# A change to a kernel

A Trainium2 kernel in raw Bass. Each change is traced through the code before it is run; then its result is given, and at the end why.

## The inputs

From the reference program:

~~~python
kernel_name = 'mk_xattn_ffn_d4_seqx_r8_a8e6a6'
~~~

The reference program's inputs, by name, type and shape:

~~~text
x: float32 [4, 512, 128]
ctx_1024: float32 [4, 77, 128]
mask_1xSxS2_ff0: float32 [1, 512, 77]
mask_BxSxS2_bk0: bool [4, 512, 77]
L0_xattn_fm_w: float32 [8, 8]
L0_xattn_fm_b: float32 [8]
L0_xattn_fc_w: float32 [128, 256]
L0_xattn_fc_b: float32 [128]
L0_ffn_Wg: float32 [128, 8]
L0_ffn_Ws1: float32 [128, 256]
L0_ffn_Ws3: float32 [128, 256]
L0_ffn_Ws2: float32 [256, 128]
L0_ffn_We1: float32 [8, 128, 256]
L0_ffn_We3: float32 [8, 128, 256]
L0_ffn_We2: float32 [8, 256, 128]
L1_xattn_Wq: float32 [128, 128]
L1_xattn_bq: float32 [128]
L1_xattn_Wk: float32 [128, 128]
L1_xattn_bk: float32 [128]
L1_xattn_Wv: float32 [128, 128]
L1_xattn_bv: float32 [128]
L1_xattn_Wo: float32 [128, 128]
L1_xattn_bo: float32 [128]
L1_ffn_gate_w: float32 [8, 128]
L1_ffn_gate_b: float32 [8]
L1_ffn_w1: float32 [8, 128, 512]
L1_ffn_b1: float32 [8, 512]
L1_ffn_w2: float32 [8, 512, 128]
L1_ffn_b2: float32 [8, 128]
L2_xattn_kernel_q: float32 [1, 1, 128, 128]
L2_xattn_kernel_k: float32 [1, 1, 128, 128]
L2_xattn_kernel_v: float32 [1, 1, 128, 128]
L2_xattn_bias_q: float32 [128]
L2_xattn_bias_k: float32 [128]
L2_xattn_bias_v: float32 [128]
L2_ffn_W1: float32 [512, 128]
L2_ffn_b1: float32 [512]
L2_ffn_W2: float32 [128, 512]
L2_ffn_b2: float32 [128]
L2_ffn_scale: float32 []
L3_xattn_Wq: float32 [128, 128]
L3_xattn_Wkv: float32 [128, 256]
L3_xattn_Wproj: float32 [128, 128]
L3_xattn_bproj: float32 [128]
L3_ffn_ln1_g: float32 [128]
L3_ffn_ln1_b: float32 [128]
L3_ffn_ln2_g: float32 [128]
L3_ffn_ln2_b: float32 [128]
L3_ffn_wq: float32 [128, 128]
L3_ffn_bq: float32 [128]
L3_ffn_wk: float32 [128, 128]
L3_ffn_bk: float32 [128]
L3_ffn_wv: float32 [128, 128]
L3_ffn_bv: float32 [128]
L3_ffn_wo: float32 [128, 128]
L3_ffn_bo: float32 [128]
L3_ffn_gate_w: float32 [128, 8]
L3_ffn_gate_b: float32 [8]
L3_ffn_w1: float32 [8, 128, 512]
L3_ffn_b1: float32 [8, 512]
L3_ffn_w2: float32 [8, 512, 128]
L3_ffn_b2: float32 [8, 128]
~~~

## The kernel

This version passes the check below. Parts that the changes do not touch are left out, as marked.

~~~python
from contextlib import ExitStack
from itertools import islice
import numpy as np
import concourse.bass as bass
from concourse import mybir
F32 = mybir.dt.float32
F32R = mybir.dt.float32r
BF16 = mybir.dt.bfloat16
U8 = mybir.dt.uint8
I32 = mybir.dt.int32
ALU = mybir.AluOpType
ACT = mybir.ActivationFunctionType
AX = mybir.AxisListType.X
NB, S, D, NK, NH = 4, 512, 128, 77, 16
NKP = NK + 1
CK = NB * NKP
# ... lines 17 to 44 left out
    def wait_ge(self, sem, value):
        if value and self.met.get(sem.name, 0) < value:
            self.met[sem.name] = value
            self.e.wait_ge(sem, value)
# ... lines 49 to 56 left out
class Banks:
# ... lines 58 to 62 left out
    def only(self, places, paired=False):
# ... lines 64 to 68 left out
    def take_at(self, k, signal, *key):
        free = self.ends.get(k)
        self.ends[k] = (signal, key)
        self.place[signal, key] = k
        return free[0].at(*free[1]) if free else (None, 0)
    def take(self, signal, *key):
# ... lines 75 to 78 left out
        return k, self.take_at(k, signal, *key)
    def take_pair(self, signal, *key):
        k = [k for k in self.order if k ^ 1 in self.order][0] & 6
        self.order = [x for x in self.order if x & 6 != k] + [k, k + 1]
        frees = [self.take_at(k + n, signal, *key) for n in (1, 0)]
        return k, frees
    def of(self, signal, *key):
        return self.place.get((signal, key), 0)
# ... lines 87 to 114 left out
def program(nc, A, out):
    with ExitStack() as ctx:
# ... lines 117 to 122 left out
        def mm(e, o, l, r, first=True, last=True):
            return e.matmul(o, l, r, start=first, stop=last, skip_group_check=True)
        PS = ctx.enter_context(nc.psum_tensor("PS", [128, 8, 512], F32))
        X = sb("X", NB * 512)
# ... lines 127 to 143 left out
        HT = sb("HT", 2 * 512)
# ... lines 145 to 149 left out
        ident = sb("ident", 128)
# ... lines 151 to 180 left out
        Hv = [Ht[:, 0:512], Ht[:, 512:1024], None]
        HTv = [HT[:, 0:512], HT[:, 512:1024]]
# ... lines 183 to 260 left out
        class Att:
            def __init__(self, vd, scale, wq, wk, wv, wo, bq, bk, bv, n0, ready, expo=False, mask=False):
                self.vd, self.scale, self.nq = vd, scale, vd // 8
                self.wq, self.wk, self.wv, self.wo, self.bq, self.bk, self.bv = wq, wk, wv, wo, bq, bk, bv
# ... lines 265 to 277 left out
        class Self:
            vd, scale, ready = 8, r8, "l3s"
            wq, wk, wv, wo = w4[:, 0:128], w4[:, 128:256], w4[:, 256:384], one(w4[:, 384:512])
# ... lines 281 to 312 left out
        turned, projected, raw, mxT = signal("turned"), signal("projected"), signal("raw"), signal("mxT")
# ... lines 314 to 317 left out
        hT, qact, kact, kcA, expd, xone = signal("hT"), signal("qact"), signal("kact"), signal("kcA"), signal("expd"), signal("xone")
# ... lines 319 to 322 left out
        rmax, mtc, vprep, otc, den_, onorm, resid = (signal("rmax"), signal("mtc"), signal("vprep"), signal("otc"), signal("den"),
                                                     signal("onorm"), signal("resid"))
# ... lines 325 to 328 left out
        banks = Banks(range(8))
# ... lines 330 to 340 left out
        def h_free(i):
# ... lines 342 to 351 left out
            return projected.at(j, att[kind].nq - 1)
# ... lines 353 to 362 left out
            return finT.at(23, 3) if s >= 2 else scored.at(22, 3, 3)
        def ks_free(s):
            return scored.at("s", s - 3, 3, 1) if s >= 3 else scored.at(23, 3, 3)
        def half(j):
            return slice(64 * (j // 2), 64 * (j // 2) + 64)
        before = {2: 0, 3: 1, 8: 2, 9: 3, 10: 8, 11: 9, 20: 10, 21: 11, 22: 20, 23: 21}
        def mx_free(key):
            return mxT.at(before[key[0]]) if key[0] in before else init.at("mxc")
        def rt_free(key):
            if key[0] == "r":
                return route_.at("p0", 1, "slot", 2 + key[1]) if key[1] < 2 else route_.at("r", key[1] - 2, "w")
            if key[0] == "r3":
                return onorm.at(22 + key[1], 3) if key[1] < 2 else route_.at("p3", 0, "slot", key[1] - 2)
            i = key[0]
            if i < 8:
                return route_.at("p0", 0, "slot", i - 6) if i >= 6 else (None, 0)
            return route_.at("r", i - 18, "w") if i < 22 else onorm.at(i - 2, 3)
        def ot_free(key):
            if key[0] == "s":
                return finT.at(*(("s", key[1] // 4) if key[1] >= 0 else (22,)), 3)
            i = key[0]
            if i in before:
                return e0.at("d", 2 * NT0 - 1) if i == 8 else q0o[1][1].all() if i == 9 else finT.at(before[i], 3)
            return ld["zero0"].all() if i == 0 else xl[3].all() if i == 20 else (None, 0)
        def oc_free(key):
            if key[0] == "s":
                return outp.at(*(("s", key[1] - 1) if key[1] else (23,)))
            i = key[0]
            return vprep.at("l0", 3) if i == 0 else capU.at(7, 3) if i == 20 else outp.at(3 if i == 8 else i - 1)
        def tensor(e, w):
            def turn(i):
                k, free = banks.take(hT, i)
                w.wait_ge(*free)
                w.wait_ge(*normed.at(i))
                w.wait_ge(*ld["c"].all())
                H = H0[units[i][1]] if units[i][0] == "l0f" else Hv[i % 2]
                for t in range(4):
                    m = e.transpose(PS[:, k, 128 * t:128 * t + 128], H[:, 128 * t:128 * t + 128], ident[:, :])
                m.then_inc(*turned(i))
                banks.hold(k)
                yield
                banks.free(k)
                yield
            def norm(i):
                return none()
            def prepare(a):
                w.wait_ge(*ld[a.ready].all())
                w.wait_ge(*ld["ctx"].all())
                if a.expo:
                    w.wait_ge(*init.at("blk"))
                for c in range(a.nq):
                    k, free = banks.take(kact, a.n0, c)
                    w.wait_ge(*free)
                    mm(e, PS[:, k, 0:CK], a.wk[:, c, :], CT[:, :]).then_inc(*kproj(a.n0, c))
                    banks.hold(k)
                    yield
                    banks.free(k)
                yield
                n = NH * a.vd
                if a.expo:
                    w.wait_ge(*init.at("wvp"))
                for b in range(NB):
                    k, free = banks.take(vprep, a.ready, b)
                    w.wait_ge(*free)
                    mm(e, PS[0:NK, k, 0:n], CT[:, NKP * b:NKP * b + NK], a.wv).then_inc(*vproj(a.ready, b))
                    banks.hold(k)
                    yield
                    banks.free(k)
            def front(i):
                kind, b = units[i]
                if kind == "l2x":
                    yield from turn(i)
                    yield from l2x_front(i)
                elif kind == "l2f":
                    yield from turn(i)
                    yield from l2f_front(i)
                else:
                    yield from cross_front(i)
# ... lines 441 to 458 stand in the diff
                a, Q = att[kind], queries_at(i)
                rn = 4 // a.nq
                w.wait_ge(*kcA.at(a.n0, a.nq - 1))
                w.wait_ge(*kcD.at(a.n0, a.nq - 1))
                w.wait_ge(*qact.at(i, a.nq - 1))
                for t in range(4):
                    for c in range(a.nq):
                        for j in range(4):
                            if c == 0:
                                w.wait_ge(*banks.take_at(j, rmax, i, t))
                            m = mm(e, PS[:, j, 308 // a.nq * c:308 // a.nq * (c + 1)], Q[32 * j:32 * j + 32, c, 128 * t:128 * t + 128],
                                   a.km[32 * j:32 * j + 32, b, rn * c:rn * c + rn, :], True, not a.mask)
                    if a.mask:
                        w.wait_ge(*masks.at("l3x"))
                        for j in range(4):
                            m = mm(e, PS[:, j, 0:308], mkb[0:NK, 512 * b + 128 * t:512 * b + 128 * t + 128], negI[0:NK, 0:308], False, True)
                    m.then_inc(*raw(i, t))
                    yield
                w.wait_ge(*banks.take_at(3, mtc, i))
                w.wait_ge(*rmax.at(i, "all"))
                for t in range(4):
                    m = e.transpose(PS[:, 3, 128 * t:128 * t + 128], MXc[i % 2][:, t, :].bitcast(F32), ident[:, :])
                m.then_inc(*mxT(i))
                yield
            def back(i):
                kind, b = units[i]
                if kind == "l2x":
                    yield from l2x_back(i)
                elif kind == "l2f":
                    yield from l2f_back(i)
                else:
                    yield from cross_back(i)
            def values(i, r):
                a, b = att[units[i][0]], units[i][1]
                w.wait_ge(*banks.take_at(0, otc, i, r))
                w.wait_ge(*vprep.at(a.ready, 3))
                if a.expo:
                    w.wait_ge(*vact.at(3))
                w.wait_ge(*expd.at(i, r, 3))
                for j in range(4):
                    m = mm(e, PS[32 * j:32 * j + 32, 0, :], vall[0:NK, b, 4 * r + j, :], slot[aslots.of(weighed, i, r, j)][0:NK, :])
                m.then_inc(*weighed(i, r))
                for j in range(4):
                    weighed.also(i, r, j)
            def cross_back(i):
                kind, b = units[i]
                a, Q = att[kind], queries_at(i)
                w.wait_ge(*mtc.at(i))
                w.wait_ge(*init.at("sel"))
                for r in range(4):
                    for j in range(4):
                        w.wait_ge(*banks.take_at(4 + j, expd, i, r, j))
                        mm(e, PS[0:NK, 4 + j, :], a.km[32 * j:32 * j + 32, b, r, :], Q[32 * j:32 * j + 32, r * a.nq // 4, :], True, False)
                    for j in range(4):
                        m = mm(e, PS[0:NK, 4 + j, :], SEL[32 * j:32 * j + 32, r, 0:NK], MTc[i % 2][32 * j:32 * j + 32, :], False, not a.mask)
                        if not a.mask:
                            m.then_inc(*scored(i, r, j))
                    if a.mask:
                        for j in range(4):
                            m = mm(e, PS[0:NK, 4 + j, :], negI[0:NK, 0:NK], mkb[0:NK, 512 * b:512 * b + 512], False, True)
                            m.then_inc(*scored(i, r, j))
                    yield
                    if r:
                        values(i, r - 1)
                        yield
            def finish(a, key, fixed):
                nc2 = NH * a.vd // 128
                for j in range(4):
                    k, free = (2 + j % 2, banks.take_at(2 + j % 2, onorm, *key, j)) if fixed else banks.take(onorm, *key, j)
                    w.wait_ge(*free)
                    w.wait_ge(*(ots if key[0] == "s" else otc).at(*key, 3))
                    for hg in range(4):
                        m = e.transpose(PS[:, k, 128 * hg:128 * hg + 128], outputs_at(key, hg)[:, 128 * j:128 * j + 128], ident[:, :])
                    m.then_inc(*finT(*key, j))
                    yield
                for c in range(nc2):
                    k, free = (2 + c, banks.take_at(2 + c, oc, *key, c)) if fixed else banks.take(oc, *key, c)
                    w.wait_ge(*free)
                    for j in range(4):
                        w.wait_ge(*onorm.at(*key, j))
                        m = e.transpose(PS[:, k, 128 * j:128 * j + 128], ON[:, 256 * j + 128 * c:256 * j + 128 * c + 128], ident[:, :])
                    m.then_inc(*finN(*key, c))
                    yield
                k, free = (2, banks.take_at(2, resid, *key)) if fixed else banks.take(resid, *key)
# ... lines 543 to 556 left out
            def gate(b):
# ... lines 558 to 561 left out
                w.wait_ge(*hT.at(i))
                w.wait_ge(*ld["c2"].all())
                for t in range(4):
                    m = mm(e, PS[:, k, 8 * t:8 * t + 8], HTv[i % 2][:, 128 * t:128 * t + 128], gates[:, 0:8])
# ... lines 566 to 574 left out
                R = rt[:, 512 * (i % 2):512 * (i % 2) + 448]
# ... lines 576 to 581 left out
            def shared(b):
                i = 4 + b
                w.wait_ge(*ld["l0f"].all())
                for c in range(2):
                    for u in range(2):
                        k, free = banks.take(*((glu, i, c) if u else (silu, i, c)))
                        w.wait_ge(*free)
                        w.wait_ge(*hT.at(i))
                        mm(e, PS[:, k, :], W13[:, 8, 256 * u + 128 * c:256 * u + 128 * c + 128], HTv[i % 2]).then_inc(*up0(i, c, u))
# ... lines 591 to 612 left out
            def experts0():
                reg = {}
                def turn0(q):
# ... lines 616 to 619 left out
                    for t in range(n):
                        m = e.transpose(PS[:, k, 128 * t:128 * t + 128], raws0[q % 2][:, 128 * t:128 * t + 128], ident[:, :])
# ... lines 622 to 635 left out
                def middle(i):
# ... lines 637 to 639 left out
                    for c in range(2):
                        m = e.transpose(PS[:, k, 128 * c:128 * c + 128], hid0[i % 3][:, 128 * c:128 * c + 128], ident[:, :])
                    m.then_inc(*e0("m", i))
                    yield
                def down(i):
                    q, t = tiles0[i]
                    k = 6 + q % 2
                    if t == 0:
                        w.wait_ge(*banks.take_at(k, d0e if q % 2 else a0e, "o", q))
# ... lines 649 to 657 left out
            def route(b):
# ... lines 659 to 662 left out
                for t in range(4):
                    m = e.transpose(PS[:, k, 128 * t:128 * t + 128], row1[b % 2][:, t, 0:128], ident[:, :])
# ... lines 665 to 678 left out
                R = rt[:, 512 * (b % 2):512 * (b % 2) + 512]
# ... lines 680 to 682 left out
            def capacity():
                w.wait_ge(*ld["l1f"].all())
                def turn1(x):
# ... lines 686 to 688 left out
                    for n, (s, c) in enumerate(CP):
                        m = e.transpose(PS[:, k, s:s + c], raws1[x % R1][0:c, n, 0:128], ident[0:c, 0:c])
# ... lines 691 to 729 left out
            def l2x_front(i):
                k, free = banks.take(act2, i, "q")
                w.wait_ge(*free)
                w.wait_ge(*hT.at(i))
                mm(e, PS[:, k, :], S2v[:, 0:128], HTv[i % 2]).then_inc(*pe2(i, "q"))
                yield
            def l2x_back(i):
# ... lines 737 to 747 left out
                P = slot[aslots.of(pe2, i, "o")]
                for t in range(4):
                    m = mm(e, PS[:, k, 128 * t:128 * t + 128], P[0:NK, 128 * t:128 * t + 128], VP[0:NK, 128 * b:128 * b + 128])
# ... lines 751 to 771 left out
            def l2f_back(i):
                par = i % 2
                w1, w2 = W1x[:, 512 * par:512 * par + 512], W2x[:, 512 * par:512 * par + 512]
                for c in range(4):
                    k, free = banks.take(act2, i, "up", c)
                    w.wait_ge(*free)
                    w.wait_ge(*hT.at(i))
                    w.wait_ge(*dve2.at(i, "w1"))
                    mm(e, PS[:, k, :], w1[:, 128 * c:128 * c + 128], HTv[par]).then_inc(*pe2(i, "up", c))
# ... lines 781 to 795 left out
            def self_norms(b):
                par = b % 2
                yield from idle(8)
                k, free = banks.take(hT, "s", b)
                w.wait_ge(*free)
                w.wait_ge(*normed.at("s", b))
                for t in range(4):
                    m = e.transpose(PS[:, k, 128 * t:128 * t + 128], Hv[par][:, 128 * t:128 * t + 128], ident[:, :])
# ... lines 804 to 810 left out
                w.wait_ge(*hT.at("s", b))
                w.wait_ge(*ld["l3s"].all())
                for c in range(4):
                    m = mm(e, PS[:, k, 128 * c:128 * c + 128], HTv[par][:, 128 * c:128 * c + 128], a4.wv)
# ... lines 815 to 818 left out
                for n, wt in enumerate((a4.wq, a4.wk)):
                    k, free = banks.take(qsplit, "n", b, n)
                    w.wait_ge(*free)
                    mm(e, PS[:, k, :], wt, HTv[par]).then_inc(*projected("n", b, n))
                    yield
            def first(s):
                b, g = s // 4, s % 4
                w.wait_ge(*pinit.at("sel"))
                for n, (N, done) in enumerate(((QN[b % 2], qact), (KNv[b % 2], kact))):
# ... lines 828 to 831 left out
                    mm(e, PS[:, k, :], SELm[:, 2 * n + 1, g, :], N[1], False, True).then_inc(*(kproj if n else projected)("s", s))
                    yield from idle(3 if n else 2)
            def second(s):
                Q, K = QS[s % 3], KS[s % 3]
                w.wait_ge(*qact.at("s", s))
# ... lines 837 to 846 left out
            def maxima(s):
# ... lines 848 to 850 left out
                e.transpose(PS[0:16, k, 0:128], MXs[s % 2].bitcast(F32), ident[:, :]).then_inc(*mxT("s", s))
# ... lines 852 to 864 left out
            def fourth(s):
                b, g, par = s // 4, s % 4, s // 4 % 2
                vv = V4[par].rearrange("p (c h k) -> p c h k", c=4, h=16)
                w.wait_ge(*banks.take_at(7, ots, "s", b, g))
# ... lines 869 to 884 left out
            def route3(b):
# ... lines 886 to 889 left out
                for t in range(4):
                    m = e.transpose(PS[:, k, 128 * t:128 * t + 128], row3[b % 2][:, t, 0:128], ident[:, :])
# ... lines 892 to 906 left out
                R = rt[:, 512 * (b % 2):512 * (b % 2) + 512]
# ... lines 908 to 917 left out
                for t in range(4):
                    m = e.transpose(PS[0:8, k, 128 * t:128 * t + 128], R[:, 112 + 8 + 8 * t:112 + 16 + 8 * t], ident[:, :])
# ... lines 920 to 943 left out
            def experts3():
                reg = {}
                w.wait_ge(*ld["l3f"].all())
                def turn3(q):
# ... lines 948 to 950 left out
                    for t in range(quads3[q][2]):
                        m = e.transpose(PS[:, k, 128 * t:128 * t + 128], raws3[q % 4][:, t, 0:128], ident[:, :])
# ... lines 953 to 966 left out
                def middle(i):
# ... lines 968 to 970 left out
                    for c in range(4):
                        m = e.transpose(PS[:, k, 128 * c:128 * c + 128], slot[i % 3][:, 128 * c:128 * c + 128], ident[:, :])
                    m.then_inc(*e3("m", i))
                    yield
                def down(i):
                    k, free = banks.take(resid, "out", i)
                    w.wait_ge(*free)
                    w.wait_ge(*(a3e if i % 2 else d3e).at("m", i))
                    for c in range(4):
                        m = mm(e, PS[:, k, 0:128], slot[3 + i % 3][:, 128 * c:128 * c + 128],
                               RA[:, bass.ds(reg[i] * 512 + (4096 + 128 * c), 128)], c == 0, c == 3)
                    m.then_inc(*e3("d", i))
                    yield
                yield from steps3(up, turn3, middle, down)
            def hook(name, places=()):
                if name == "banks":
                    banks.only(places)
                elif name == "self":
                    banks.only(range(7), True)
                elif name == "experts3":
                    banks.only(range(8))
            order(norm, ahead, front, back, tail, prepare, route, capacity, l2_prepare, self_norms, first, second, maxima, third, fourth, tail4,
                  route3, place3, experts3, gate, shared, place0, experts0, gather0, hook)
        def scalar(e, w):
            def turn(i):
                yield
                w.wait_ge(*turned.at(i))
                w.wait_ge(*h_free(i))
                e.activation(HTv[i % 2], PS[:, banks.of(hT, i), :], ACT.Copy).then_inc(*hT(i))
                yield
            def norm(i):
                return none()
            def prepare(a):
                for c in range(a.nq):
                    yield
                    P = PS[:, banks.of(kact, a.n0, c), 0:CK].rearrange("p (b k) -> p b k", b=4)
                    w.wait_ge(*kproj.at(a.n0, c))
                    if a.n0:
                        w.wait_ge(*kcA.at(a.n0 - 1, 0))
                        w.wait_ge(*kcD.at(a.n0 - 1, 0))
                    if a.expo:
                        w.wait_ge(*init.at("bq"))
                        e.activation(EK[c], P, ACT.Exp, bias=a.bk, scale=1.0).then_inc(*kact(a.n0, c))
                    elif a.bk is None:
                        e.activation(EK[c], P, ACT.Copy).then_inc(*kact(a.n0, c))
                    else:
                        w.wait_ge(*ld["cb"].all())
                        e.activation(EK[c], P, ACT.Identity, bias=a.bk, scale=1.0).then_inc(*kact(a.n0, c))
                    w.wait_ge(*kact.at(a.n0, c))
                    w.wait_ge(*ld["c"].all())
                    if a.n0 == 2:
                        w.wait_ge(*scored.at(3, 3, 3))
                    for r in range(1, 4 // a.nq, 2):
                        r += c * 4 // a.nq
                        m = e.activation(a.km[:, :, r, :], EK[c][:, :, 0:NK], ACT.Copy, scale=a.rows[r])
                    m.then_inc(*kcA(a.n0, c))
                yield
                for b in range(NB):
                    yield
                    if a.expo:
                        n = NH * a.vd
                        w.wait_ge(*vprep.at(a.ready, b))
                        E = slot[8 + b % 2]
                        e.activation(vall[0:NK, b, :, 0:a.vd], E[0:NK, 0:n].rearrange("p (h c) -> p h c", c=a.vd), ACT.Exp).then_inc(*vact(b))
            def front(i):
                kind, b = units[i]
                if kind not in att:
                    yield from turn(i)
                if kind == "l2x":
                    yield
                    w.wait_ge(*pe2.at(i, "q"))
                    w.wait_ge(*(pe2.at(i - 2, "s") if i >= 14 else capD.at(7)))
                    e.activation(QP[:, 512 * (i % 2):512 * (i % 2) + 512], PS[:, banks.of(act2, i, "q"), :], ACT.Relu,
                                 bias=cols[:, 10:11], scale=1.0).then_inc(*act2(i, "q"))
                elif kind == "l2f":
                    yield from idle(4)
                else:
                    yield from cross_front(i)
            def ahead(i):
                kind, b = units[i]
# ... lines 1051 to 1060 stand in the diff
                        w.wait_ge(*init.at("bq"))
                        e.activation(Q[:, c, :], P, ACT.Exp, bias=a.bq, scale=1.0).then_inc(*qact(i, c))
                    elif a.bq is None:
                        e.activation(Q[:, c, :], P, ACT.Copy).then_inc(*qact(i, c))
                    else:
                        w.wait_ge(*ld["cb"].all())
                        e.activation(Q[:, c, :], P, ACT.Identity, bias=a.bq, scale=1.0).then_inc(*qact(i, c))
                    yield
            def cross_front(i):
                a = att[units[i][0]]
                yield from idle(4)
                if a.mask:
                    w.wait_ge(*rmax.at(i, "all"))
                    w.wait_ge(*rt_free((i,)))
                    X1 = rt[:, 512 * (i % 2):512 * (i % 2) + 64].rearrange("p (t r i) -> p t i r", t=4, r=4)
                    for s in range(4):
                        m = e.activation(X1[:, s], MXc[i % 2][:, s, :].rearrange("p (i c) -> p i c", i=4)[:, :, 0:4].bitcast(F32), ACT.Exp,
                                         bias=0.0, scale=-a.scale)
                    m.then_inc(*xone(i))
                yield
            def back(i):
                kind, b = units[i]
                if kind == "l2x":
                    yield
                    s, free = aslots.take(pe2, i, "o")
                    w.wait_ge(*free)
                    w.wait_ge(*pe2.at(i, "s"))
                    e.activation(slot[s][0:NK, :], PS[0:NK, banks.of(act2, i, "s"), :], ACT.Relu, bias=0.0,
                                 scale=1.0 / float(np.sqrt(np.float32(128)))).then_inc(*act2(i, "s"))
                    yield from idle(2)
                elif kind == "l2f":
                    for c in range(4):
                        s, free = aslots.take(pe2, i, "down", c)
                        w.wait_ge(*free)
                        w.wait_ge(*pe2.at(i, "up", c))
                        e.activation(slot[s], PS[:, banks.of(act2, i, "up", c), :], ACT.Gelu, bias=cols[:, 13 + c:14 + c],
                                     scale=1.0).then_inc(*act2(i, "up", c))
                        yield
                    yield
                else:
                    yield from cross_back(i)
            def cross_back(i):
                a = att[units[i][0]]
                for r in range(4):
                    for j in range(4):
                        s, free = aslots.take(weighed, i, r, j)
                        w.wait_ge(*free)
                        w.wait_ge(*scored.at(i, r, j))
                        e.activation(slot[s][0:NK, :], PS[0:NK, 4 + j, :], ACT.Exp, bias=0.0, scale=a.scale).then_inc(*expd(i, r, j))
                    yield
                    if r:
                        yield
            def finish(a, key):
                nc2 = NH * a.vd // 128
                yield from idle(4)
                for c in range(nc2):
                    w.wait_ge(*finN.at(*key, c))
                    w.wait_ge(*oc_free(key))
                    e.activation(OC[:, 512 * c:512 * c + 512], PS[:, banks.of(oc, *key, c), :], ACT.Copy).then_inc(*oc(*key, c))
                    yield
                yield
            def tail(i):
                kind, b = units[i]
                if kind in att:
                    yield
                    yield from finish(att[kind], (i,))
            def gate(b):
                i = 4 + b
                yield from turn(i)
                yield from idle(14)
                gv = rt[:, 512 * (i % 2) + 384:512 * (i % 2) + 392]
                w.wait_ge(*route_.at(i, 15))
                e.activation(gv, gv, ACT.Exp, bias=0.0, scale=-1.0).then_inc(*aroute(i))
                yield
                yield
            def shared(b):
                i = 4 + b
                for c in range(2):
                    s, free = aslots.take(down0, i, c)
# ... lines 1140 to 1146 left out
            def experts0():
                def turn0(q):
# ... lines 1149 to 1152 left out
                    e.activation(xts0[q % 2][:, 0:128 * n], PS[:, banks.of(a0e, "x", q), 0:128 * n], ACT.Copy).then_inc(*a0e("x", q))
# ... lines 1154 to 1158 left out
                def middle(i):
                    if i % 2:
                        w.wait_ge(*e0.at("m", i))
                        w.wait_ge(*(e0.at("d", i - 3) if i >= 3 else finT.at(2, 3)))
                        e.activation(hidT0[i % 3], PS[:, banks.of(a0e, "m", i), 0:256], ACT.Copy).then_inc(*a0e("m", i))
                    yield
                def down(i):
# ... lines 1166 to 1168 left out
                    if t == n - 1 and q % 2 == 0:
                        w.wait_ge(*e0.at("d", i))
                        w.wait_ge(*o0_free(q))
                        e.activation(res0[q % 2][:, 0:128 * n], PS[:, 6, 0:128 * n], ACT.Copy).then_inc(*a0e("o", q))
# ... lines 1173 to 1175 left out
            def route(b):
# ... lines 1177 to 1179 left out
                e.activation(T1, PS[:, banks.of(aroute, b, "T"), :], ACT.Copy).then_inc(*aroute(b, "T"))
# ... lines 1181 to 1185 left out
            def capacity():
                def up(x):
                    for c in range(4):
                        if c % 2 == 0:
                            P = slot[(4 * x + c) % 8]
# ... lines 1191 to 1193 left out
                            e.activation(P[:, 0:CAP], PS[:, banks.of(capA, "m", x, c), 0:CAP], ACT.Relu,
# ... lines 1195 to 1211 left out
            def self_norms(b):
                yield from idle(9)
                w.wait_ge(*turned.at("s", b))
                w.wait_ge(*(projected.at("n", b - 2, 1) if b >= 2 else projected.at(22 + b, 0)))
                w.wait_ge(*ld["cb"].all())
                e.activation(HTv[b % 2], PS[:, banks.of(hT, "s", b), :], ACT.Identity, bias=cols[:, 26:27],
                             scale=cols[:, 25:26]).then_inc(*hT("s", b))
                yield from idle(2)
                for n, (N, bias_) in enumerate(((QN[b % 2], a4.bq), (KNv[b % 2], a4.bk))):
                    w.wait_ge(*projected.at("n", b, n))
# ... lines 1222 to 1224 left out
                    elif b >= 2:
                        w.wait_ge(*(kproj if n else projected).at("s", 4 * b - 5))
                    e.activation(N[0], PS[:, banks.of(qsplit, "n", b, n), :], ACT.Identity, bias=bias_, scale=1.0).then_inc(*qact("n", b, n))
                    yield
            def first(s):
                yield
                w.wait_ge(*projected.at("s", s))
                w.wait_ge(*qs_free(s))
                e.activation(QS[s % 3], PS[:, banks.of(qact, "s", s), :], ACT.Copy).then_inc(*qact("s", s))
# ... lines 1234 to 1242 left out
            def maxima(s):
                w.wait_ge(*mxT.at("s", s))
                w.wait_ge(*(mq[s % 2].at("s", s - 2) if s >= 2 else scored.at(23, 3, 3)))
                e.activation(MTs[s % 2][0:16, :], PS[0:16, banks.of(mts, "s", s), 0:128], ACT.Copy).then_inc(*mts("s", s))
# ... lines 1247 to 1257 left out
            def fourth(s):
# ... lines 1259 to 1262 left out
                e.activation(outputs_at(("s", b), g), PS[:, 7, :], ACT.Copy).then_inc(*ots("s", b, g))
# ... lines 1264 to 1266 left out
            def route3(b):
# ... lines 1268 to 1276 left out
                e.activation(pick3[b][0:8, :], PS[0:8, banks.of(a3e, b, "w"), :], ACT.Copy).then_inc(*a3e(b, "w"))
# ... lines 1278 to 1280 left out
            def experts3():
# ... lines 1282 to 1288 left out
                def up(i):
                    if i % 2 == 0:
                        w.wait_ge(*e3.at("u", i))
                        w.wait_ge(*p3_free("m", i))
                        e.activation(slot[i % 3], PS[:, banks.of(a3e, "u", i), :], ACT.Copy).then_inc(*a3e("u", i))
# ... lines 1294 to 1309 left out
        def vector(e, w):
# ... lines 1311 to 1333 left out
            def norm(i):
# ... lines 1335 to 1339 left out
                yield from layernorm(Xb[b], H0[b] if kind == "l0f" else Hv[i % 2], i % 2, (i,), x_at(i), own_free(i))
            def prepare(a):
# ... lines 1342 to 1358 left out
                for b in range(NB):
# ... lines 1360 to 1369 left out
                    elif a.bv is None:
# ... lines 1371 to 1375 left out
            def front(i):
# ... lines 1377 to 1381 left out
                elif kind == "l2f":
# ... lines 1383 to 1425 left out
            def back(i):
                kind, b = units[i]
                if kind == "l2x":
                    yield
                    P = slot[aslots.of(pe2, i, "o")]
                    w.wait_ge(*act2.at(i, "s"))
                    w.wait_ge(*ld["l2m"].all())
                    e.tensor_tensor(P[0:NK, :], P[0:NK, :], mkf[0:NK, :], ALU.add).then_inc(*dve2(i, "s"))
# ... lines 1434 to 1436 left out
                elif kind == "l2f":
# ... lines 1438 to 1457 left out
            def finish(a, key, par, dst, row, x1=None):
                vd, nc2 = a.vd, NH * a.vd // 128
                for j in range(4):
                    O = PS[:, banks.of(onorm, *key, j), :].rearrange("p (h c) -> p h c", c=32)
                    R = den[:, 64 * par + 16 * j:64 * par + 16 * j + 16]
# ... lines 1463 to 1510 left out
            def gate(b):
# ... lines 1512 to 1514 left out
                R = rt[:, 512 * (i % 2):512 * (i % 2) + 448]
# ... lines 1516 to 1556 left out
            def shared(b):
                i = 4 + b
                for c in range(2):
                    P = slot[aslots.of(down0, i, c)]
                    w.wait_ge(*silu.at(i, c))
                    w.wait_ge(*up0.at(i, c, 1))
                    e.tensor_tensor(P, P, PS[:, banks.of(glu, i, c), :], ALU.mult).then_inc(*glu(i, c))
# ... lines 1564 to 1567 left out
            def place0(g):
# ... lines 1569 to 1588 left out
                for b in (2 * g, 2 * g + 1):
                    R = rt[:, 512 * (b % 2):512 * (b % 2) + 448]
                    C, P = R[:, 32:64], R[:, 312:376].rearrange("p (a x) -> p a x", a=2)
# ... lines 1592 to 1596 left out
                    e.tensor_tensor(P, picks, C.rearrange("p (o x) -> p o x", o=1).broadcast_to((128, 2, 32)), ALU.mult).then_inc(*route_(*key, 7, b))
# ... lines 1598 to 1611 left out
            def experts0():
                def turn0(q):
                    yield
                def up(i):
                    w.wait_ge(*a0e.at("s", i))
                    P = hid0[i % 3]
                    e.tensor_tensor(P, P, PS[:, banks.of(d0e, "h", i), 256:512], ALU.mult).then_inc(*d0e("h", i))
# ... lines 1619 to 1647 left out
            def route(b):
# ... lines 1649 to 1657 left out
                R = rt[:, 512 * (b % 2):512 * (b % 2) + 448]
# ... lines 1659 to 1753 left out
            def self_norms(b):
# ... lines 1755 to 1757 left out
                yield from layernorm(Yb[b], Hv[par], par, ("s", b), normed.at("y", b), turned.at("s", b - 2) if b >= 2 else turned.at(22 + b))
# ... lines 1759 to 1768 left out
                for n, (N, bias_) in enumerate(((QN[b % 2], a4.bq), (KNv[b % 2], a4.bk))):
                    w.wait_ge(*qact.at("n", b, n))
# ... lines 1771 to 1792 left out
            def route3(b):
                key = ("r3", b)
                R = rt[:, 512 * (b % 2):512 * (b % 2) + 448]
# ... lines 1796 to 1823 left out
            def place3(g):
# ... lines 1825 to 1846 left out
                for b in (2 * g, 2 * g + 1):
                    R = rt[:, 512 * (b % 2):512 * (b % 2) + 448]
# ... lines 1849 to 1916 left out
            def hook(name, *a):
                if name == "masks":
                    w.wait_ge(*ld["l2"].all())
                    e.tensor_copy(mkb[0:NK, :], mk8[0:NK, :])
                    i3 = ident[0:NK, 0:NK].rearrange("p (o k) -> p o k", o=1).broadcast_to((NK, 4, NK))
                    e.tensor_scalar(negI[0:NK, 0:4 * NK].rearrange("p (h k) -> p h k", h=4), i3, -BIG, None, ALU.mult).then_inc(*masks("l3x"))
                elif name == "l3x1":
# ... lines 1924 to 1929 left out
                elif name == "self":
# ... lines 1931 to 2069 left out
        def sync(e, w):
            def load(name, dst, src):
                e.dma_start(dst, src).then_inc(*ld[name]())
            def front(i):
# ... lines 2074 to 2076 left out
                if kind == "l2f":
# ... lines 2078 to 2080 left out
                    e.dma_start(lt.rearrange("o (t d) -> o t d", t=16), Hv[i % 2][1:17, 0:128]).then_inc(*lq[i % 2](i))
                    yield from idle(4)
                elif kind == "l2x":
# ... lines 2084 to 2158 left out
            def hook(name, *a):
# ... lines 2160 to 2162 left out
                elif name == "l1x0":
# ... lines 2164 to 2176 left out
                elif name == "l1x":
                    w.wait_ge(*outp.at(11))
                    load("l1b", b2r, A["l1_b2r"])
                elif name == "capacity":
# ... lines 2181 to 2185 left out
                elif name == "l2m":
                    w.wait_ge(*capD.at(7))
                    load("l2m", mkf[0:NK, :], A["mfT"])
                elif name == "l3x1":
# ... lines 2190 to 2200 left out
            load("c", ident[:, :], A["c_ident"])
            load("l0b", OC[0:NK, 0:512], A["fm_br"])
            for b in range(1, NB):
                x_in(b)
            load("c2", tri[:, :], A["c_tri"])
            load("c2", rev[:, :], A["c_rev"])
            load("c2", gates[:, :].rearrange("p (l e) -> p l e", l=3), A["gates"].rearrange("l p e -> p l e"))
            load("rb", bias[:, 0:1024].rearrange("p (r d) -> p r d", r=8), A["rows"].rearrange("r p d -> p r d"))
            load("cb", cols[:, 2:40], A["colb"])
            load("rb", rt[:, 960:976], A["gateb"])
            load("l0f", W13, A["l0_w13"].rearrange("e p n -> p e n"))
            load("l0f", W2m, A["l0_w2"].rearrange("e (c p) n -> p e c n", p=128))
            load("l1", S1[:, 0:512], A["l1_w"])
            load("l2", mk8[0:NK, :], A["mbT"])
            load("l2", b1t[:, :], A["b1"])
            load("l2", b2t[0:8, :], A["b2"])
            load("c2", off1[:, :], A["c_off"])
            load("c0", C0, A["c_0"])
            w.wait_ge(*init.at("ot"))
            for i in range(2):
                z = d0[i].rearrange("(p t) d -> p (t d)", p=128)
                load("zero0", z[:, 0:2048], OT[:, 0:2048])
                load("zero0", z[:, 2048:128 * NT0], OT[:, 0:128 * NT0 - 2048])
            w.wait_ge(*ld["zero0"].all())
            for i in range(2):
                z, z0 = d3[i].rearrange("(p t) d -> p (t d)", p=128), d0[i].rearrange("(p t) d -> p (t d)", p=128)
                load("zero3", z[:, 0:128 * NT0], z0)
                load("zero3", z[:, 128 * NT0:ROW * NT], z0[:, 0:ROW * NT - 128 * NT0])
            load("zero", dbuf.rearrange("(p t) d -> p (t d)", p=128), A["c_fill"])
            order(nothing, nothing, front, nothing, nothing, nothing, route, capacity, nothing, nothing, nothing, nothing, maxima, nothing, nothing,
                  nothing, nothing, nothing, experts3, nothing, nothing, nothing, experts0, nothing, hook)
            for q in fin:
                w.wait_ge(*q.all())
        def p3_free(step, i):
            return e3.at(step, i - 3) if i >= 3 else weighed.at("s", 15, 3)
        def x3_free(q):
            return e3.at("u", tiles3.index((q - 2, quads3[q - 2][2] - 1))) if q >= 2 else kproj.at("s", 15)
        def raw3_free(q):
            if q >= 4:
                return resid.at("o", q - 4)
            return (weighed.at("s", 11, 3), kproj.at("s", 15), scored.at("s", 15, 3, 1), scored.at("s", 15, 3, 1))[q]
        def o3_free(q):
            return fin[q % 2].at(q - 2, quads3[q - 2][2] - 1) if q >= 2 else weighed.at("s", 15, 3)
        def o0_free(q):
            return q0o[(q - 2) // Q0][q % 2].at(q - 2) if q >= 2 else finT.at(3, 3)
        def steps0(up, turn0, middle, down):
            yield from turn0(0)
            for i in range(2 * NT0 + 2):
                if i < 2 * NT0:
                    yield from up(i)
                    q, t = tiles0[i]
                    if t == 1 and q + 1 < len(quads0):
                        yield from turn0(q + 1)
                if 0 <= i - 1 < 2 * NT0:
                    yield from middle(i - 1)
                if 0 <= i - 2:
                    yield from down(i - 2)
        def place_at(i):
            return sum(1 for _ in islice(tiles0, i)) + sum(1 for q, t in tiles0[:i] if t == 1 and q + 1 < len(quads0)) + 1 + max(i - 1, 0) + max(i - 2, 0)
        def steps3(up, turn3, middle, down):
            yield from turn3(0)
            for i in range(2 * NT + 2):
                if i < 2 * NT:
                    yield from up(i)
                    q, t = tiles3[i]
                    if t == (2 if q == Q3 - 1 else 1) and q + 1 < len(quads3):
                        yield from turn3(q + 1)
                if 0 <= i - 1 < 2 * NT:
                    yield from middle(i - 1)
                if 0 <= i - 2:
                    yield from down(i - 2)
        def order(norm, ahead, front, back, tail, prepare, route, capacity, l2_prepare, self_norms, first, second, maxima, third, fourth, tail4,
                  route3, place3, experts3, gate, shared, place0, experts0, gather0, hook):
            FRONT = {"l2x": 3, "l2f": 6}
            BACK = {"l2x": 3, "l2f": 5}
            RING = {8: [4, 5], 9: [1], 12: range(8), 20: [4, 5, 6, 7], 21: [1]}
            def cross(i):
                return 0 <= i < 24 and units[i][0] in att
            def run(i, *more, norm_at=(0.1, 0.3, 0.32, 0.5, 0.55), ahead_at=(0.62, 0.82, 0.89)):
# ... lines 2280 to 2285 stand in the diff
                if i < 24:
                    streams.append((front(i), [0.03, 0.25, 0.5, 0.75, 0.95] if cross(i) else FRONT[units[i][0]]))
                if cross(i - 1) and i != 12:
                    streams.append((back(i - 1), [0.06, 0.31, 0.38, 0.56, 0.63, 0.81, 0.84]))
                elif i not in (0, 8, 12):
                    n = BACK[units[i - 1][0]]
                    streams.append((back(i - 1), 2 * n, 0.05) if i == 20 else (back(i - 1), [0.2, 0.45, 0.87, 1.2]) if n == 3 else (back(i - 1), n, 0.2))
                if cross(i - 2) and i not in (12, 13):
                    two = att[units[i - 2][0]].nq == 2
                    if 10 <= i <= 12:
                        at = [0.12, 0.15, 0.2, 0.32, 0.34, 0.4] + ([0.41, 0.46] if two else [0.46])
                    else:
                        at = [0.12, 0.4, 0.44, 0.66, 0.7, 0.86] + ([0.9, 0.97] if two else [0.97])
                    streams.append((tail(i - 2), at))
                if i < 23 and i != 11:
                    streams.append((norm(i + 1), list(norm_at)))
                    if cross(i + 1) and not i + 1 in (8, 20):
                        streams.append((ahead(i + 1), list(ahead_at)))
                weave(*streams, *more)
            weave((prepare(a0), 7), (norm(0), 5))
            for i in range(4):
                run(i)
            gate_at = lambda t, n=1.0: [t + n * x for x in (0.0, 0.04, 0.14, 0.17, 0.18, 0.19, 0.2, 0.21, 0.22, 0.23, 0.24, 0.25, 0.26, 0.27, 0.28,
                                                            0.29, 0.48, 0.52)]
            hook("banks", [1])
            weave((back(3), [0.06, 0.31, 0.38, 0.56, 0.63, 0.81, 0.88]), (tail(2), [0.12] + [0.4 + 0.07 * n for n in range(8)]),
                  (norm(5), [0.01, 0.06, 0.07, 0.2, 0.25]), (gate(0), gate_at(0.03, 0.9)), (gate(1), gate_at(0.51, 0.85)))
            hook("l0f0")
            hook("banks", [1, 4, 5, 6, 7])
            weave((place0(0), [0.0, 0.02, 0.06, 0.1, 0.12, 0.13, 0.2, 0.27, 0.34, 0.41, 0.48, 0.52, 0.54]),
                  (tail(3), [0.04 + 0.05 * n for n in range(9)]), (norm(6), [0.03, 0.06, 0.065, 0.18, 0.2]), (gate(2), gate_at(0.35)),
                  (shared(0), [0.05, 0.12, 0.22]), (shared(1), [0.28, 0.38, 0.6]), (norm(7), [0.52, 0.55, 0.56, 0.75, 0.78]))
            tiles = experts0()
            part = lambda a, b: (islice(tiles, place_at(b) - place_at(a) if b < 2 * NT0 else None), place_at(b) - place_at(a))
            hook("banks", range(6))
            weave(part(0, 23), (gate(3), gate_at(0.02, 0.3)), (shared(2), [0.25, 0.28, 0.36]), (shared(3), [0.6, 0.65, 0.75]),
                  (place0(1), [0.22, 0.24, 0.26, 0.28, 0.3] + [0.31 + 0.05 * n for n in range(8)]))
            second_rows = gather0(1)
            weave(part(23, 36), (gather0(0), [0.2, 0.25, 0.3, 0.35, 0.8]), (prepare(a1), 6),
                  (islice(second_rows, 4), [0.45, 0.5, 0.55, 0.9]), (norm(8), [0.81, 0.84, 0.85, 0.97, 0.98]))
            run(8, part(36, 46), (second_rows, [0.28, 0.3]), norm_at=(0.32, 0.37, 0.38, 0.56, 0.6))
            run(9, (gather0(2), [0.01, 0.02, 0.03, 0.04, 0.76]), (gather0(3), [0.06, 0.07, 0.86, 0.87, 0.99]),
                norm_at=(0.77, 0.78, 0.8, 0.89, 0.9), ahead_at=(0.96, 0.98))
            hook("l1x0")
            routes = [route(b) for b in range(3)]
            route_end = [0.04, 0.05, 0.08, 0.13, 0.14, 0.16, 0.205, 0.21, 0.22, 0.23]
            run(10, (islice(routes[0], 10), [0.51, 0.56, 0.61, 0.66, 0.71, 0.865, 0.9, 0.92, 0.94, 0.96]))
            run(11, (routes[0], route_end), (islice(routes[1], 10), [0.51, 0.56, 0.61, 0.66, 0.71, 0.82, 0.87, 0.9, 0.93, 0.96]))
            weave((back(11), [0.06, 0.31, 0.38, 0.56, 0.63, 0.81, 0.88]), (tail(10), [0.05 * n for n in range(9)]), (routes[1], route_end),
                  (routes[2], 20, 0.47), (tail(11), [0.92 + 0.02 * n for n in range(9)]), (route(3), 20, 1.05))
            hook("banks", range(8))
            hook("l1x")
            hook("masks")
            weave((prepare(a3), 6))
            weave((capacity(), 1))
            hook("capacity")
            hook("l2m")
            weave((l2_prepare(), 6))
            weave((norm(12), 6))
            for i in range(12, 24):
                run(i)
                hook({21: "l3x1"}.get(i, ""))
            weave((back(23), [0.06, 0.31, 0.38, 0.56, 0.63, 0.81, 0.88]), (tail(22), [0.05 * n for n in range(9)]), (self_norms(0), 20))
            hook("self")
            scores, values = {}, {}
            for i in range(19):
                b, g = i // 4, i % 4
                streams = []
                if i < 16:
                    streams.append((first(i), [0.31, 0.345, 0.43, 0.475, 0.6]))
                if 1 <= i <= 16:
                    streams.append((second(i - 1), [0.125 * n for n in range(8)]))
                if 2 <= i <= 17:
                    streams.append((maxima(i - 2), [0.08]))
                    scores[i], values[i] = third(i - 2), fourth(i - 2)
                    streams.append((islice(scores[i], 5), [0.395 + 0.125 * n for n in range(5)]))
                    streams.append((islice(values[i], 3), [0.675, 0.8, 0.925]))
                if i >= 3:
# ... lines 2364 to 2393 left out
        for engine in (tensor, scalar, vector, gpsimd, sync):
# ... lines 2395 to 2418 left out
def kernel(**inputs):
# ... lines 2420 to 2423 left out
    I = {k: _np.asarray(v) for k, v in inputs.items()}
# ... lines 2425 to 2449 left out
    C = {
# ... lines 2451 to 2501 left out
~~~

## The check

Each version is built for the chip and then run in the instruction-level simulator with its race detector on. The run must end, and the outputs must be finite and agree with the reference within bounds. A version can fail by a data race, a semaphore race, a deadlock, NaN or inf, wrong values, a read of memory that it has not written, or a refusal by the build. The simulator fills memory that was never written with NaN and refuses most reads of bytes that still belong to an earlier tile.

## Change 1, to the kernel above

~~~diff
--- before.py
+++ after.py
@@ -441,18 +441,19 @@
             def ahead(i):
                 kind, b = units[i]
                 a = att[kind]
-                w.wait_ge(*banks.take_at(1, hT, i))
+                k = 5 if i in (1, 21) else 1
+                w.wait_ge(*banks.take_at(k, hT, i))
                 w.wait_ge(*normed.at(i))
                 w.wait_ge(*ld["c"].all())
                 for t in range(4):
-                    m = e.transpose(PS[:, 1, 128 * t:128 * t + 128], Hv[i % 2][:, 128 * t:128 * t + 128], ident[:, :])
+                    m = e.transpose(PS[:, k, 128 * t:128 * t + 128], Hv[i % 2][:, 128 * t:128 * t + 128], ident[:, :])
                 m.then_inc(*turned(i))
                 yield
                 for c in range(a.nq):
-                    w.wait_ge(*banks.take_at(1 - c, qact, i, c))
+                    w.wait_ge(*banks.take_at(k - c, qact, i, c))
                     w.wait_ge(*hT.at(i))
                     w.wait_ge(*ld[a.ready].all())
-                    mm(e, PS[:, 1 - c, :], a.wq[:, c, :], HTv[i % 2]).then_inc(*projected(i, c))
+                    mm(e, PS[:, k - c, :], a.wq[:, c, :], HTv[i % 2]).then_inc(*projected(i, c))
                     yield
             def cross_front(i):
                 kind, b = units[i]
@@ -1051,10 +1052,10 @@
                 a, Q = att[kind], queries_at(i)
                 w.wait_ge(*turned.at(i))
                 w.wait_ge(*h_free(i))
-                e.activation(HTv[i % 2], PS[:, 1, :], ACT.Copy).then_inc(*hT(i))
+                e.activation(HTv[i % 2], PS[:, banks.of(hT, i), :], ACT.Copy).then_inc(*hT(i))
                 yield
                 for c in range(a.nq):
-                    P = PS[:, 1 - c, :]
+                    P = PS[:, banks.of(qact, i, c), :]
                     w.wait_ge(*projected.at(i, c))
                     w.wait_ge(*q_free((i,), 0))
                     if a.expo:
@@ -2280,6 +2281,10 @@
                 if i in RING:
                     hook("banks", RING[i])
                 first = i in (0, 8, 12, 20)
+                if i == 0:
+                    norm_at, ahead_at = (0.04, 0.06, 0.08, 0.26, 0.28), (0.52, 0.77, 0.79)
+                elif i == 20:
+                    norm_at, ahead_at = (0.06, 0.08, 0.1, 0.26, 0.28), (0.36, 0.46)
                 streams = []
                 if cross(i) and first:
                     streams.append((ahead(i), [0.0, 0.01, 0.02]))
~~~

### Trace

1. Hunks in order.
- Tensor `ahead(i)`: bank `k = 5 if i in (1, 21) else 1` replaces bank 1 for the transposes of H; the query projections go to `k - c` instead of `1 - c`. Touches PSUM banks 5 and 4, `hT`, `turned`, `qact`, `projected`.
- Scalar `ahead(i)`: reads `banks.of(hT, i)` and `banks.of(qact, i, c)` instead of the literals 1 and `1 - c`.
- `run(i)`: for i = 0 and i = 20 new `norm_at` and `ahead_at`. This moves `norm(1)`, `ahead(1)`, `norm(21)` and `ahead(21)` earlier in every engine's stream.

2. Do both engines name the same bank? `take_at` executes `self.place[signal, key] = k`. Tensor calls `take_at(k, hT, i)` and `take_at(k - c, qact, i, c)`, so the keys are `(hT, (i,))` and `(qact, (i, c))`. Scalar asks `banks.of(hT, i)` and `banks.of(qact, i, c)`, the same keys. The engine loop `for engine in (tensor, scalar, vector, gpsimd, sync)` runs tensor, so the places are recorded when scalar looks. For other i the answers are 1 and `1 - c`, as before. For i = 1 they are 5, then 5 and 4; for i = 21 they are 5. Closed by `self.place[signal, key] = k`.

3. How many queries do units 1 and 21 have? `prepare` yields nq + 1 + NB times on tensor at most (one per kact, one between, one per vprep). `weave((prepare(a0), 7)...)` gives nq = 2 for layer 0; `weave((prepare(a3), 6))` gives nq = 1, matching `projected.at(22 + b, 0)`. So unit 1 uses banks 5 and 4, and unit 21 uses bank 5 only. No index leaves 0..7.

4. Are there enough steps? Tensor `ahead` yields once after the transposes and once per c: three for unit 1, two for unit 21. The new tuples hold `(0.52, 0.77, 0.79)` and `(0.36, 0.46)`. The last yield has no instruction after it, in either engine. `run(9)` already uses a pair for unit 10. `norm_at` keeps five entries. Nothing is dropped by the counts.

5. Run 0: who else is on banks 4 and 5? `prepare(a0)` takes two kact banks and four vprep banks from `Banks(range(8))`; whichever held 4 and 5 last is in `ends`, so `take_at(5, hT, 1)` waits on that consumer. In run 0, `back(-1)` is not started: `cross(-1)` is false and i = 0 is excluded by `elif i not in (0, 8, 12)`. `tail(-2)` fails too. `front(0)` uses banks 0..3 (`take_at(j, rmax, i, t)` and `take_at(3, mtc, i)`). So 4 and 5 are idle after prepare.

Then for c = 0, `take_at(5, qact, 1, 0)` waits for `hT(1)`, so the projection does not overwrite the transposes before scalar copies them; c = 1 takes bank 4. In run 1, `back(0)` does `take_at(4 + j, expd, 0, 0, j)`: j = 0 waits on `qact(1, 1)` and j = 1 on `qact(1, 0)`. Both are the scalar reads of these banks. The PSUM collision rule of the Trainium skill (two engines in one bank and quadrant) is respected by these waits, since they are completion increments on the readers.

6. Does run 0 stall in a ring? Vector finishes `norm(1)` at 0.28; `ahead(1)` transposes at 0.52. Before 0.28 vector has front steps at 0.03 and 0.25, and tensor has its own front steps at the same fractions, all ahead of 0.52. The x load of batch 1 is issued by `x_in(b)` early in sync, ahead of `w.wait_ge(*init.at("ot"))`; its body is left out. The order remains norm, then transpose, then copy, then projection. No tensor wait points at a tensor instruction placed later.

7. Run 20: the ring is `RING[20] = [4, 5, 6, 7]`, and unit 19 is l2f, whose `back(19)` takes ring banks with `banks.take(act2, i, "up", c)`. Can `take_at(5, hT, 21)` clobber bank 5? `take_at` ignores holds, but it returns the last owner's release. `back(19)` is woven as `(back, 10, 0.05)`; taken as spacing of a tenth, up 0..3 fall at 0.05, 0.15, 0.25, 0.35, and down at 0.45. The body of `weave` is left out. At 0.36 all four ups are issued, so the owner of bank 5 is one of `act2(19, "up", c)`, and the transposes wait for that Gelu. Scalar places the Gelus at the same fractions, before its `ahead` copy. No race.

8. What if the down product lands on bank 5, between transposes and projection? Then its `take` finds `ends[5] = (hT, 21)` and waits for the copy at 0.36; the projection at 0.46 finds the down's owner and waits for its reader. That reader follows from the already issued down product, provided it is issued within that step; the lines of the down product (781 to 795) are left out. After four takes a four-bank ring would come back to the bank of up 0, so with the order 4, 5, 6, 7 down is on 4. With down on 4 the wait chain points backwards.

9. HT reuse: `HTv[21 % 2]` is `HTv[1]`, and `l2f_back(19)` reads `HTv[par]` with par = 1 in its up products. Is the earlier copy a race? Scalar waits `h_free(21)`, whose body is left out, but it is a wait per unit rather than per position. As a deadlock question: the copy needs up 3 of unit 19. Tensor issues up 3 at 0.35, before the transposes at 0.36 and surely before the projection at 0.46, which waits on `hT(21)`. With spacing shifted by half a step up 3 would be at 0.40, still before 0.46. The ups wait for earlier bank owners, `hT(19)` and `dve2(19, "w1")`, not for scalar's copy of unit 21, except that up 3 on bank 5 in that shifted case would wait for `hT(21)`, which waits for up 3. That needs ring order to put up 3 on 5 and spacing to be shifted. With the start value 0.05 used as an offset, as `(route(3), 20, 1.05)` and `(routes[2], 20, 0.47)` suggest, it does not arise.

10. `norm(21)` now starts at 0.06, into `Hv[1]`. Unit 19's readers of `Hv[1]` are its transposes and the sync copy `Hv[i % 2][1:17, 0:128]`, both in `front(19)` of run 19; `own_free(21)` is passed to `layernorm` and left out. The input is `Xb[1]`, last updated by unit 17 in run 18, while `back(19)` updates batch 3. So nothing norm 21 needs is produced by vector's later `back(19)` steps, and vector does not wait on itself.

11. Query buffer: scalar waits `q_free((i,), 0)` before writing Q, unchanged. Q of unit 21 was already written in run 20 before `back(20)` read unit 20's Q, so its lifetime against unit 20 is the same. The vector front at 0.25 precedes the transposes at 0.36, so `normed(21)` is not behind a reduction that tensor has yet to feed.

12. After run 20: `back(20)` in run 21 takes bank 5 with `take_at(4 + 1, expd, 20, 0, 1)` and waits `qact(21, 0)`. Bank 1 is now free of unit 21: its last owner is `rmax(20, 3)`, and the next users wait on that. The matmuls in `ahead` use `start=True, stop=True` over all 512 columns and the bank's 128 partitions, and `take_at` makes them wait for the last owner's reader, so no accumulation group of another unit is split.

13. Forecast: every moved access carries its own bank record. The riskiest access is the transposes of unit 21 into bank 5 amid `back(19)`'s ring, closed by `free = self.ends.get(k)` with all four up products already issued at 0.36. The residual risk is a cycle through left-out `h_free` or `weave`. A pass is the likely result.

Verdict before the run: it passes the check (chance of passing: 85 in 100).

### Result

The version passed the check.

## Why change 1 passed

A near version failed with a data race:

~~~text
PsumBankConflict: PSUM bank conflict (core 0): Activation READ(PS) and the earlier DVE READ(PS) both use PSUM bank 1, partitions 0-31, and nothing orders them: the earlier instruction is DVE instruction #50 and engine Activation is only synchronized with DVE instructions through #49.
Prior Instruction I-2625 : DVE TensorReduce wait:S[raw]>=3 out=[dt.float32r@KB_set+3744:[[6144, 128], [32, 4], [1, 4]]] in=[dt.float32@PS_set:[[4096, 128], [512, 4], [77, 4], [1, 77]]] op=AluOpType.max axis=AxisListType.X  update:S[rmax]++1
[cut]
~~~

From that version to this one:

~~~diff
--- before.py
+++ after.py
@@ -1053,8 +1053,8 @@
                 w.wait_ge(*turned.at(i))
                 w.wait_ge(*h_free(i))
-                e.activation(HTv[i % 2], PS[:, 1, :], ACT.Copy).then_inc(*hT(i))
+                e.activation(HTv[i % 2], PS[:, banks.of(hT, i), :], ACT.Copy).then_inc(*hT(i))
                 yield
                 for c in range(a.nq):
-                    P = PS[:, 1 - c, :]
+                    P = PS[:, banks.of(qact, i, c), :]
                     w.wait_ge(*projected.at(i, c))
                     w.wait_ge(*q_free((i,), 0))
~~~

The easiest break was a split between the bank tensor writes and the bank scalar reads. For units 1 and 21 tensor now transposes into bank 5 through `take_at(k, hT, i)` and projects into `k - c`. Scalar finds the same banks with `banks.of(hT, i)` and `banks.of(qact, i, c)`, because `take_at` stored `self.place[signal, key] = k` under those keys and tensor is traced first. Scalar's `turned` and `projected` waits then cover the bank it reads, and the next owner waits for the scalar read that `take_at` returns.

The near version differs only in scalar's literals, `PS[:, 1, :]` and `1 - c`. Its message shows an Activation read of PS in bank 1 unordered with a DVE max reduce waiting `S[raw]>=3`, whose input spans four banks. That reduce is likely unit 0's third (t = 2), fed at 0.5, with `ahead(1)` starting at 0.52. Scalar's waits cover tensor's bank 5 and say nothing about the reduce that owns bank 1.

The deciding rule is in the message and on the Trainium skill's PSUM page: two engines on one bank and quadrant must be ordered, reads against reads included.

On a chip. No chip run of this version is shown, and a pass in the simulator leaves that open.

The trace in hindsight. Step 2 decided the case: same keys, tensor traced first, so both engines name one bank; the near version's run confirms that this is the risk. Step 5 carried the other half, the owner waits on banks 4 and 5. The pass settles, for the simulator, the doubts about a cycle or race around unit 21. Steps 7, 8 and 9 rested on left-out `weave`, `h_free` and the down product, with the 0.05 offset guessed; step 10 leaned on the left-out `own_free` and step 6 on the body of `x_in`. The shifted-spacing deadlock in step 9 is not run.

To carry over. When a producer's PSUM bank becomes variable, check that every consumer on another engine looks up the same recorded bank: a leftover literal reads a bank whose current owner its waits do not cover.
